# A change to a kernel

A Trainium2 kernel in raw Bass. Each change is traced through the code before it is run; then its result is given, and at the end why.

## The inputs

From the reference program:

~~~python
kernel_name = 'mk_perceiver_d2_seqx_r8_4ee57b'
~~~

The reference program's inputs, by name, type and shape:

~~~text
x: float32 [16, 64, 256]
ctx_512: float32 [16, 128, 64]
L0_xattn_Wq: float32 [2048, 256]
L0_xattn_w_kc_q: float32 [16, 128, 192]
L0_xattn_w_kc_kv: float32 [16, 128, 64]
L0_xattn_W_qr: float32 [16, 192, 64]
L0_xattn_W_kr: float32 [16, 64, 64]
L0_xattn_Wo: float32 [256, 2048]
L0_attn_c_attn_w: float32 [256, 768]
L0_attn_c_attn_b: float32 [768]
L0_attn_c_proj_w: float32 [256, 256]
L0_attn_c_proj_b: float32 [256]
L0_attn_cam_gate: float32 [128]
L0_attn_cam_w0: float32 [1]
L0_attn_cam_w1: float32 [1]
L0_ffn_w_gate: float32 [1024, 256]
L0_ffn_w_up: float32 [1024, 256]
L0_ffn_w_down: float32 [256, 1024]
L0_ffn_ln_weight: float32 [1024]
L1_xattn_Wq: float32 [2048, 256]
L1_xattn_w_kc_q: float32 [16, 128, 192]
L1_xattn_w_kc_kv: float32 [16, 128, 64]
L1_xattn_W_qr: float32 [16, 192, 64]
L1_xattn_W_kr: float32 [16, 64, 64]
L1_xattn_Wo: float32 [256, 2048]
L1_attn_W_Q: float32 [16, 256, 128]
L1_attn_b_Q: float32 [16, 128]
L1_attn_W_K: float32 [16, 256, 128]
L1_attn_b_K: float32 [16, 128]
L1_attn_W_V: float32 [16, 256, 128]
L1_attn_b_V: float32 [16, 128]
L1_attn_W_O: float32 [16, 128, 256]
L1_attn_b_O: float32 [256]
L1_ffn_w_gating: float32 [2, 256, 1024]
L1_ffn_w_linear: float32 [1024, 256]
~~~

## The kernel

This version passes the check below. Parts that the changes do not touch are left out, as marked.

~~~python
from contextlib import ExitStack
import numpy as np
import concourse.bass as bass
from concourse import mybir
ALU = mybir.AluOpType
ACT = mybir.ActivationFunctionType
AX = mybir.AxisListType
F32 = mybir.dt.float32
F16 = mybir.dt.float16
BF16 = mybir.dt.bfloat16
F8 = mybir.dt.float8e4
P = 128
B, S, D = 16, 64, 256
L, DC, DCQ, R, K = 128, 64, 192, 64, 128
H = 16
# ... lines 16 to 18 left out
TH = TILES // 2
# ... lines 20 to 26 left out
BIG = 3.0e38
# ... lines 28 to 31 left out
def wait(eng, sem, value):
    if isinstance(value, int) and value <= 0:
        return
    eng.wait_ge(sem, value)
def settle(eng, n, passed):
    if not isinstance(n, int):
        eng.sem_inc(passed)
def accumulate(nc, out, factors):
    last = len(factors) - 1
    for n, (lhs, rhs) in enumerate(factors):
        mm = nc.tensor.matmul(out, lhs, rhs, start=(n == 0), stop=(n == last))
    return mm
def split_factors(hi, lo, other_hi, other_lo):
    return [(hi, other_hi), (hi, other_lo), (lo, other_hi)]
# ... lines 46 to 48 left out
    normed, turned = g.sem(f"{tag}_normed"), g.sem(f"{tag}_turned")
# ... lines 50 to 61 left out
        rows = slice(*groups[q])
# ... lines 63 to 66 left out
        rows = slice(*groups[q])
# ... lines 68 to 75 left out
    def transpose(pe, k):
        pe.wait_ge(normed, 2 * k + 2)
        wait(pe, hi_done if store else lo_done, k - 1)
        for j in range(2):
            for c in range(CC):
                mm = nc.tensor.transpose(turn[k % 2][:, c, j, :], m.all_xn[:, 2 * k + j, c * P:(c + 1) * P],
                                         m.ident[:])
        mm.then_inc(turned, 1)
# ... lines 84 to 113 left out
    ln.statistics, ln.scale, ln.lows = statistics, scale, lows
# ... lines 115 to 132 left out
        for out, first, table in ((m.kv2[:, :, 0, :], kv[:], cos),
                                  (crossed[:, :, 0:hd], kv[:, :, hd:DC], sin[:, :, 0:hd]),
                                  (crossed[:, :, hd:DC], kv[:, :, 0:hd], sin[:, :, hd:DC])):
# ... lines 136 to 141 left out
    bank = [g.bank[k][:] for k in (6, 7)]
# ... lines 143 to 175 left out
    HD = P // 2
    def high(act, n, u, half):
        act.wait_ge(done, products * (2 * n + half + 1))
        src = g.bank[first_bank + half][:].rearrange("p (b s) -> p b s", b=BH)
# ... lines 180 to 184 left out
        src = g.bank[first_bank + half][:].rearrange("p (b s) -> p b s", b=BH)
# ... lines 186 to 194 left out
    raw = own.enter_context(nc.sbuf_tensor("raw_attn", [P, CC, 3 * D], F32))
    loaded, stepped = g.sem("attn_loaded"), g.sem("attn_stepped")
    def load(eng):
        eng.dma_start(raw[:], a["l0_attn_w"]).then_inc(loaded, 16)
        for dst, name in ((m.attn_proj, "l0_proj_w"), (m.qk_bias, "l0_qk_bias"), (m.cam_gate, "l0_gate_vec")):
            eng.dma_start(dst[:], a[name]).then_inc(g.l0_loaded, 16)
        for dst, name in ((m.v_bias, "l0_v_bias"), (m.proj_bias, "l0_proj_bias"), (m.cam_w0, "l0_w0"),
                          (m.cam_w1, "l0_w1"), (m.ln_weight, "l0_ln_weight")):
            n = dst.shape[1]
            eng.dma_start(dst[:], a[name].rearrange("(a n) -> a n", a=1).broadcast_to([P, n]))\
                .then_inc(g.l0_loaded, 16)
        eng.dma_start(m.mask[:], a["pair_mask"]).then_inc(g.l0_loaded, 16)
        eng.dma_start(m.ident_h[:], a["ident_h"]).then_inc(g.l0_loaded, 16)
# ... lines 208 to 214 left out
    prep.load, prep.split = load, split
# ... lines 216 to 223 left out
    inverse = own.enter_context(nc.sbuf_tensor("ffn_inverse", [P, 3], F32))
# ... lines 225 to 242 left out
        after(nc.gpsimd.tensor_tensor(out=inverse[:], in0=m.ffn_mean[:], in1=minus_one[:], op=ALU.pow))
# ... lines 244 to 256 left out
        def sb(name, shape, dt):
            return own.enter_context(nc.sbuf_tensor(name, shape, dt))
# ... lines 259 to 265 left out
        loaded = [g.sem(f"p0_loaded{u}") for u in range(2)]
# ... lines 267 to 282 left out
        block = own.enter_context(nc.Block())
# ... lines 284 to 297 left out
            def step(n, u, i, more):
                wait(sp, m_done, n - 1)
                wait(sp, o_done, n - 1)
                for dst, name in ((wqr, "l0_wqr"), (wkr, "l0_wkr"), (wkcq, "l0_wkcq"), (wq, "l0_wq"),
                                  (wkv, "l0_wkv"), (wo, "l0_wo")):
                    sp.dma_start(dst[u][:], a[name][n]).then_inc(loaded[u], 16)
                if isinstance(n, int) and n == 1:
                    keys.sync(sp)
                    prep.load(sp)
# ... lines 307 to 350 left out
            def step(n, u, i, more):
                v = 1 - u
                if more:
                    multiply_a(n + 1, v, i + u)
                project(n, u, 0)
                if more:
                    multiply_b(n + 1, v)
                    multiply_o(n + 1, v)
                    multiply_m(n + 1, v)
                project(n, u, 1)
                if isinstance(n, int) and n in KEY_GROUPS:
                    keys.tensor(pe, KEY_GROUPS[n])
# ... lines 363 to 386 left out
            def step(n, u, i, more):
                v = 1 - u
                if more:
                    keep_a(n + 1)
                lat.high(act, n, u, 0)
                if more:
                    keep_b(n + 1)
                    keep_o(n + 1)
                    keep_m(n + 1, v)
                lat.high(act, n, u, 1)
                if isinstance(n, int) and n in KEY_GROUPS:
                    keys.scalar(act, KEY_GROUPS[n])
# ... lines 399 to 410 left out
            def step(n, u, i, more):
                lat.low(dve, n, u, 0)
                if more:
                    keep_m(n + 1, 1 - u)
                lat.low(dve, n, u, 1)
                if isinstance(n, int) and n in KEY_GROUPS:
                    keys.vector(dve, KEY_GROUPS[n])
# ... lines 418 to 425 left out
        def sb(name, shape, dt):
            return own.enter_context(nc.sbuf_tensor(f"{tag}_{name}", shape, dt))
        probs = [sb(f"probs{u}", [P, PAIRS, L], F32) for u in range(2)]
        probs_t = [sb(f"probs_t{u}", [P, PAIRS, P], F32) for u in range(2)]
        keys = [sb(f"keys{u}", [P, DC], F32) for u in range(2)]
        ctx_t = sb("ctx_t", [P, PAIRS, 2, S], F32)
        neg_max = [sb(f"neg_max{u}", [P, PAIRS], F32) for u in range(2)]
        total = [sb(f"total{u}", [P, PAIRS], F32) for u in range(2)]
        inverse = [sb(f"inverse{u}", [P, PAIRS], F32) for u in range(2)]
        scored, maxed, exped = g.sem(f"{tag}_scored"), g.sem(f"{tag}_maxed"), g.sem(f"{tag}_exped")
        inverted, normed = g.sem(f"{tag}_inverted"), g.sem(f"{tag}_normed")
        turned, turn_kept = g.sem(f"{tag}_turned"), g.sem(f"{tag}_turn_kept")
        keys_kept, mixed, mix_kept = g.sem(f"{tag}_keys"), g.sem(f"{tag}_mixed"), g.sem(f"{tag}_mix_kept")
        out_done, added = g.sem(f"{tag}_out"), g.sem(f"{tag}_added")
        ln = normalise_steps(nc, g, f"{tag}_ln", groups=((0, TH), (TH, TILES - 1), (TILES - 1, TILES)))
        score_bank = [g.bank[k][:].rearrange("p (n l) -> p n l", n=HP) for k in (0, 1)]
        turn_bank = [g.bank[k][:].rearrange("p (n l) -> p n l", n=HP) for k in (2, 3)]
        mix_bank, out_bank = [g.bank[4][:], g.bank[6][:]], g.bank[5][:, 0:D]
        block = own.enter_context(nc.Block())
# ... lines 445 to 448 left out
        def tile_loop(eng, step, after=lambda i: None):
# ... lines 450 to 502 left out
            def step(i, head, middle, tail):
                for u in range(2):
                    j = 2 * i + u
                    if head:
                        for q in range(2):
                            act.wait_ge(maxed, 2 * j + q + 1)
                            wait(act, turned, 2 * j + q - 3)
                            for n in range(q * HP, (q + 1) * HP):
                                e = nc.scalar.activation(probs[u][:, n, :], score_bank[q][:, n - q * HP, :],
                                                         ACT.Exp, bias=neg_max[u][:, n:n + 1],
                                                         accum_out=total[u][:, n:n + 1])
                            e.then_inc(exped, 1)
# ... lines 515 to 518 left out
            def step(i, head, middle, tail):
                for u in range(2):
                    j = 2 * i + u
                    if head:
                        wait(pool, mixed, j - 1)
                        nc.gpsimd.tensor_copy(keys[u][:], m.kv2[:, j, 0, :]).then_inc(keys_kept, 1)
                    if head:
                        for q in range(2):
                            at = slice(q * HP, (q + 1) * HP)
                            pool.wait_ge(inverted, 2 * j + q + 1)
                            nc.gpsimd.tensor_tensor(
                                out=probs[u][:, at, :], in0=probs[u][:, at, :],
                                in1=inverse[u][:, at].unsqueeze(2).broadcast_to([P, HP, L]),
                                op=ALU.mult).then_inc(normed, 1)
# ... lines 533 to 584 left out
def self_attention_cam(nc, g):
    m = g.m
    SCALE = 1.0 / float(np.sqrt(D // H))
    with ExitStack() as own:
        def sb(name, shape, dt=F32):
            return own.enter_context(nc.sbuf_tensor(f"sa_{name}", shape, dt))
        qk = [sb(f"qk{u}", [P, 4, P]) for u in range(2)]
        v = [sb(f"v{u}", [P, D]) for u in range(2)]
        masked = [sb(f"masked{w}", [P, P]) for w in range(2)]
        probs = [sb(f"probs{w}", [P, P]) for w in range(2)]
        probs_t = [sb(f"probs_t{w}", [P, P]) for w in range(2)]
        neg_max = [sb(f"neg_max{w}", [P, 1]) for w in range(2)]
        total = [sb(f"total{w}", [P, 1]) for w in range(2)]
        inverse = [sb(f"inverse{w}", [P, 1]) for w in range(2)]
# ... lines 599 to 601 left out
        qk_done, v_done = g.sem("sa_qk_done"), g.sem("sa_v_done")
        qk_kept, v_kept = g.sem("sa_qk_kept"), g.sem("sa_v_kept")
        scored = [g.sem(f"sa_scored{w}") for w in range(2)]
        maxed = [g.sem(f"sa_maxed{w}") for w in range(2)]
        exped = [g.sem(f"sa_exped{w}") for w in range(2)]
        inverted = [g.sem(f"sa_inverted{w}") for w in range(2)]
        normed = [g.sem(f"sa_normed{w}") for w in range(2)]
        turned = [g.sem(f"sa_turned{w}") for w in range(2)]
        turn_kept = [g.sem(f"sa_turn_kept{w}") for w in range(2)]
        cam_done, cam_tanh, cam_kept = g.sem("sa_cam_done"), g.sem("sa_cam_tanh"), g.sem("sa_cam_kept")
        mixed, mix_kept = g.sem("sa_mixed"), g.sem("sa_mix_kept")
        out_done, added, biased = g.sem("sa_out"), g.sem("sa_added"), g.sem("sa_biased")
        weighed = g.sem("sa_weighed")
        qk_bank = g.bank[0][:].rearrange("p (k n) -> p k n", k=4)
        v_bank, out_bank = g.bank[1][:, 0:D], g.bank[5][:, 0:D]
        score_bank = [g.bank[2][:, w * P:(w + 1) * P] for w in range(2)]
        turn_bank = [g.bank[3][:, 0:P], g.bank[6][:, 0:P]]
        cam_bank = g.bank[4][:, 0:P]
        mix_bank = g.bank[7][:, 0:D].rearrange("p (c n) -> p c n", c=CC)
        prep = ternary_weight_steps(nc, g, own)
        block = own.enter_context(nc.Block())
# ... lines 623 to 639 left out
        def _(pe):
# ... lines 641 to 644 left out
            def project_qk(i):
                wait(pe, qk_kept, i)
                for k in range(4):
                    factors = []
# ... lines 649 to 653 left out
            def project_v(i):
                wait(pe, v_kept, i)
                factors = []
# ... lines 657 to 701 left out
        def _(act):
# ... lines 703 to 706 left out
            def softmax_exp(w, t):
                act.wait_ge(maxed[w], t + 1)
                wait(act, turned[w], t)
                nc.scalar.activation(probs[w][:], masked[w][:], ACT.Exp, bias=neg_max[w][:], scale=-1.0,
                                     accum_out=total[w][:]).then_inc(exped[w], 1)
# ... lines 712 to 715 left out
            def step(i, u, head, tail, ahead):
# ... lines 717 to 725 left out
                if head:
                    act.wait_ge(cam_done, i + 1)
                    wait(act, scored[1], i - 1)
                    nc.scalar.activation(cam[u][:], cam_bank, ACT.Tanh,
                                         scale=m.cam_gate[:]).then_inc(cam_tanh, 1)
# ... lines 731 to 797 left out
def ternary_ffn(nc, g):
    m = g.m
    FT, TWOS = FFN // P, TILES // 2
    with ExitStack() as own:
        def sb(name, shape, dt=F32):
            return own.enter_context(nc.sbuf_tensor(f"tf_{name}", shape, dt))
# ... lines 804 to 822 left out
        down_done, added = g.sem("tf_down"), g.sem("tf_added")
# ... lines 824 to 828 left out
        block = own.enter_context(nc.Block())
# ... lines 830 to 888 left out
        def _(act):
# ... lines 890 to 892 left out
            def silu(t):
                for q in range(2):
                    act.wait_ge(gated, 2 * t + q + 1)
                    wait(act, multiplied, 2 * (t - 2) + q + 1)
                    nc.scalar.activation(gate[t % 2][:, q, :], gate_bank[q], ACT.Silu,
                                         scale=gate_scale[:, t:t + 1]).then_inc(silued, 1)
# ... lines 899 to 902 left out
            def sum_squares(t):
                act.wait_ge(multiplied, 2 * t + 2)
                wait(act, squared, t)
                nc.scalar.activation(square[:], h[t // 2 % 2][:, t % 2, :], ACT.Square,
                                     accum_out=squares[:, t:t + 1]).then_inc(squared, 1)
# ... lines 908 to 918 left out
        def _(dve):
# ... lines 920 to 981 left out
            def add(t):
# ... lines 983 to 1012 left out
def cross_project_rotary(nc, g):
    m, a = g.m, g.a
    NCH = 2 * DCQ // P
    with ExitStack() as own:
        def sb(name, shape, dt=F32):
            return own.enter_context(nc.sbuf_tensor(f"r1_{name}", shape, dt))
# ... lines 1019 to 1027 left out
        loaded = g.r1_loaded
        tables, cleared = g.sem("r1_tables"), g.sem("r1_cleared")
# ... lines 1030 to 1039 left out
        LOADS, HD = 6, P // 2
        BLOCKS = ((0, 0, P, 0), (1, 0, HD, 0), (1, HD, P, 1), (2, 0, P, 1))
        ln = normalise_steps(nc, g, "ln1")
        block = own.enter_context(nc.Block())
# ... lines 1044 to 1050 left out
            def step(n, u, i, more):
                for k in range(STEPS):
                    pool.wait_ge(turned_high, STEPS * n + k + 1)
                    wait(pool, big_used, STEPS * n + k - 2)
                    nc.gpsimd.tensor_tensor(out=turned_lo[k % NCH][:], in0=turned_q[k % NCH][:],
                                            in1=turned_hi[k % NCH][:], op=ALU.subtract).then_inc(turned_low, 1)
# ... lines 1057 to 1061 left out
            def step(n, u, i, more):
                if isinstance(n, int) and n < 2:
                    return
                sp.wait_ge(g_done, n - 1)
                sp.wait_ge(a_done, n - 1)
                sp.wait_ge(o_done, n - 1)
                load_rotary_pair(nc, g, sp, n, u)
            pair_loop(sp, step)
        @block.tensor
        def _(pe):
# ... lines 1072 to 1080 left out
            def multiply_a(n, u):
                wait(pe, a_kept, n)
                for k in range(2):
                    at = k * DCQ // 2
# ... lines 1085 to 1096 left out
            def big(n, u, k):
                half, c = k // NCH, k % NCH
# ... lines 1099 to 1101 left out
                factors = []
                for q in range(CC):
                    xs = [x[:, q, half * TH:(half + 1) * TH, :] for x in (m.xt_hi, m.xt_lo)]
# ... lines 1105 to 1107 left out
            def fold(n, u, k):
                half, c = k // NCH, k % NCH
                if c == 0:
                    wait(pe, lat.lo_done, 2 * (2 * n + half - 1))
                pe.wait_ge(turned_low, STEPS * n + k + 1)
                factors = []
# ... lines 1114 to 1145 left out
        def _(act):
            def keep_g(n, u):
                act.wait_ge(g_done, n + 1)
                wait(act, big_done, 2 * NCH * (n - 1))
                for c in range(CC):
                    nc.scalar.activation(big_hi[u][:, c, :], g_bank[c], ACT.Copy).then_inc(g_hi, 1)
            def keep_a(n, u):
                act.wait_ge(a_done, n + 1)
                wait(act, big_used, STEPS * (n - 1))
                if isinstance(n, int) and n < 2:
                    act.wait_ge(cleared, 4)
# ... lines 1157 to 1160 left out
            def keep_o(n):
                act.wait_ge(o_done, n + 1)
                nc.scalar.activation(m.out_mat[:, n, :], o_bank, ACT.Copy).then_inc(o_kept, 1)
            def high(n, k):
                act.wait_ge(rotated, STEPS * n + k + 1)
                wait(act, big_used, STEPS * n + k - 2)
                nc.scalar.activation(turned_hi[k % NCH][:], turned_q[k % NCH][:],
                                     ACT.Copy).then_inc(turned_high, 1)
            def step(n, u, i, more):
                v = 1 - u
                for k in range(STEPS):
                    high(n, k)
                    if k == 1 and not (isinstance(n, int) and n == 0):
                        lat.high(act, n - 1, v, 1)
                    if more and k == 2:
                        keep_g(n + 1, v)
                    if more and k == 3:
                        keep_a(n + 1, v)
                    if k == 4:
                        lat.high(act, n, u, 0)
                        if more:
                            keep_o(n + 1)
# ... lines 1183 to 1189 left out
        def _(dve):
            def keep_g(n, u):
                for c in range(CC):
                    dve.wait_ge(g_hi, CC * n + c + 1)
                    ins = nc.vector.tensor_tensor(big_lo[u][:, c, :], g_bank[c], big_hi[u][:, c, :],
                                                  ALU.subtract)
                ins.then_inc(g_lo, 1)
            def keep_a(n, u):
                dve.wait_ge(a_hi, n + 1)
                for c, lo, hi, h in BLOCKS:
                    cols = slice(h * DC, (h + 1) * DC)
                    ins = nc.vector.tensor_tensor(fold_lo[u][lo:hi, :, c, cols], a_bank[lo:hi, :, c, :],
                                                  fold_hi[u][lo:hi, :, c, cols], ALU.subtract)
                ins.then_inc(a_kept, 1)
            def rotate(n, k):
                dve.wait_ge(big_done, STEPS * n + k + 1)
                wait(dve, turned_low, STEPS * n + k - 2)
                src = big_bank[k % 2][:].rearrange("p (b s) -> p b s", b=BH)
                for w, table in enumerate((qcos, qsin)):
                    ins = nc.vector.tensor_tensor(
                        turned_q[k % NCH][:, w, :].rearrange("p (b s) -> p b s", b=BH), src,
                        table[:, k % NCH, :].unsqueeze(1).broadcast_to([P, BH, S]), ALU.mult)
                ins.then_inc(rotated, 1)
            def step(n, u, i, more):
                v = 1 - u
                for k in range(STEPS):
                    rotate(n, k)
                    if k == 1 and not (isinstance(n, int) and n == 0):
                        lat.low(dve, n - 1, v, 1)
                    if more and k == 2:
                        keep_g(n + 1, v)
                    if more and k == 3:
                        keep_a(n + 1, v)
                lat.low(dve, n, u, 0)
            for q in range(2):
                ln.statistics(dve, q)
            for q in range(2):
                ln.scale(dve, q)
# ... lines 1228 to 1230 left out
            dve.wait_ge(tables, 32)
            pair_loop(dve, step)
            lat.low(dve, PAIRS - 1, 1, 1)
def load_rotary_attention(nc, g, eng):
    m, a = g.m, g.a
    for v in range(2):
        eng.dma_start(m.ra_raw[v][:], a["l1_attn_w"][v]).then_inc(g.ra_loaded[v], 16)
        eng.dma_start(m.ra_bias[v][:], a["l1_attn_b"][v]).then_inc(g.ra_bias_loaded[v], 16)
        eng.dma_start(m.ra_v_bias[v][:], a["l1_attn_bv"][v]).then_inc(g.ra_v_bias_loaded[v], 16)
    for dst, name in ((m.ra_cos, "rcos"), (m.ra_sin, "rsin"), (m.ra_mask, "causal_mask")):
        eng.dma_start(dst[:], a[name]).then_inc(g.ra_tables, 16)
    eng.dma_start(m.ra_out_bias[:], a["l1_attn_bo"].rearrange("(a n) -> a n", a=1).broadcast_to([P, D]))\
        .then_inc(g.ra_tables, 16)
    eng.dma_start(m.ra_wo[:], a["l1_attn_wo"]).then_inc(g.ra_wo_loaded, 16)
def self_attention_rotary(nc, g):
# ... lines 1246 to 1251 stand in the diff
        raw, bias, v_bias, wo = m.ra_raw, m.ra_bias, m.ra_v_bias, m.ra_wo
        cos, sin, mask, out_bias = m.ra_cos, m.ra_sin, m.ra_mask, m.ra_out_bias
        w_hi = [sb(f"w_hi{v}", [P, 3, CC, P], F16) for v in range(2)]
        w_lo = [sb(f"w_lo{v}", [P, 3, CC, P], F16) for v in range(2)]
# ... lines 1256 to 1264 stand in the diff
        neg_max = [sb(f"neg_max{f}", [P, TH]) for f in range(2)]
        total = [sb(f"total{f}", [P, TH]) for f in range(2)]
        inverse = [sb(f"inverse{f}", [P, TH]) for f in range(2)]
        loaded, bias_loaded, v_bias_loaded, tables = g.ra_loaded, g.ra_bias_loaded, g.ra_v_bias_loaded, g.ra_tables
        biased, w_split = g.sem("ra_biased"), g.sem("ra_split")
# ... lines 1270 to 1333 stand in the diff
                                        op=ALU.subtract).then_inc(w_split, 1)
            split_low(0, 0)
            pool.wait_ge(tables, 64)
# ... lines 1337 to 1343 stand in the diff
                    for k in range(2):
                        pool.wait_ge(crossing, 2 * n + k + 1)
                        nc.gpsimd.tensor_tensor(out=direct[e][k][:], in0=direct[e][k][:],
                                                in1=crossed[k][:], op=ALU.add).then_inc(roped, 1)
# ... lines 1348 to 1358 stand in the diff
                    nc.gpsimd.tensor_tensor(out=wo_lo[:, heads, :], in0=wo[:, heads, :], in1=wo_hi[:, heads, :],
                                            op=ALU.subtract).then_inc(wo_low, 1)
# ... lines 1361 to 1414 stand in the diff
                    pe.wait_ge(turn_kept, n - 1)
# ... lines 1416 to 1444 stand in the diff
                    for t in range(TH):
                        ins = nc.scalar.activation(probs[1 - e][:, t, :], masked[1 - e][:, t, :], ACT.Exp,
                                                   bias=neg_max[1 - e][:, t:t + 1], scale=-1.0,
                                                   accum_out=total[1 - e][:, t:t + 1])
                    ins.then_inc(exped, 1)
                if project:
                    act.wait_ge(v_done, n + 1)
                    wait(act, mixed, n - 3)
# ... lines 1453 to 1463 stand in the diff
                    nc.scalar.activation(wo_hi[:, heads, :], wo[:, heads, :], ACT.Copy).then_inc(wo_high, 1)
            split_high(0, 0, 1)
# ... lines 1466 to 1473 stand in the diff
                src = qk_bank[k][:].rearrange("p (b s) -> p b s", b=BH)
                for dst, lo, out_lo, table, rows in (
                        (direct[e][k], 0, 0, cos, P), (crossed[k], HD, 0, sin, HD),
# ... lines 1477 to 1512 stand in the diff
                    dve.wait_ge(exped, n)
                    wait(dve, normed, n - 2)
# ... lines 1515 to 1522 stand in the diff
def gated_ffn_fp8(nc, g):
    m, a = g.m, g.a
    FT = FFN // P
    with ExitStack() as own:
        def sb(name, shape, dt=F32):
            return own.enter_context(nc.sbuf_tensor(f"gf_{name}", shape, dt))
        w8 = [sb("gate_w8", [P, CC, FFN], F8), sb("up_w8", [P, CC, FFN], F8), sb("down_w8", [P, FT, D], F8)]
        x8 = sb("x8", [P, CC, TILES, P], F8)
        gate = [sb(f"gate{q}", [P, 512], BF16) for q in range(2)]
        gate_act = [sb(f"gate_act{u}", [P, 2, 512], BF16) for u in range(2)]
        up = [sb(f"up{u}", [P, 2, 512], BF16) for u in range(2)]
        h = [sb(f"h{u}", [P, 2, 512], BF16) for u in range(2)]
        h8 = [sb(f"h8{u}", [P, FT, P], F8) for u in range(2)]
        down = [sb(f"down{u}", [P, D], BF16) for u in range(2)]
        cast = g.sem("gf_cast")
# ... lines 1538 to 1540 left out
        down_done, down_kept, added = g.sem("gf_down"), g.sem("gf_down_kept"), g.sem("gf_added")
        stored = g.sem("gf_stored")
        def store_x8(turn, k):
            return nc.scalar.activation(x8[:, :, 2 * k:2 * k + 2, :], turn, ACT.Copy, saturate=False)
# ... lines 1545 to 1549 left out
        block = own.enter_context(nc.Block())
        def tile_loop(eng, step):
            for i in range(TILES + 4):
                step(i, i % 2)
        def has(i, behind):
            return 0 <= i - behind < TILES
        @block.sync
        def _(sp):
            def step(i, u):
                if has(i, 4):
                    sp.wait_ge(added, i - 3)
                    sp.dma_start(a["out"].rearrange("(t p) d -> t p d", p=P)[i - 4], m.x[:, i - 4, :])\
                        .then_inc(stored, 16)
# ... lines 1563 to 1597 left out
        def _(act):
            def step(i, u):
                v = 1 - u
                if has(i, 0):
                    for q in range(2):
                        act.wait_ge(upped, 2 * i + q + 1)
                        wait(act, multiplied, 2 * (i - 2) + q + 1)
                        nc.scalar.activation(up[u][:, q, :], up_bank[q], ACT.Copy).then_inc(up_kept, 1)
                        act.wait_ge(gate_kept, 2 * i + q + 1)
                        nc.scalar.activation(gate_act[u][:, q, :], gate[q][:],
                                             ACT.Gelu_apprx_tanh).then_inc(gelued, 1)
                if has(i, 3):
                    act.wait_ge(down_done, i - 2)
                    wait(act, added, i - 4)
                    nc.scalar.activation(down[v][:], down_bank, ACT.Copy).then_inc(down_kept, 1)
# ... lines 1613 to 1619 left out
        def _(dve):
            def step(i, u):
# ... lines 1622 to 1632 left out
                if has(i, 1):
                    for q in range(2):
# ... lines 1635 to 1637 left out
                        nc.vector.tensor_tensor(h[v][:, q, :], gate_act[v][:, q, :], up[v][:, q, :],
                                                ALU.mult).then_inc(multiplied, 1)
                if has(i, 4):
                    dve.wait_ge(down_kept, i - 3)
                    nc.vector.tensor_tensor(m.x[:, i - 4, :], m.x[:, i - 4, :], down[u][:],
                                            ALU.add).then_inc(added, 1)
            ln.vector(dve)
            tile_loop(dve, step)
def build_program(nc, a):
    with ExitStack() as ctx:
        def sb(name, shape, dt=F32):
            return ctx.enter_context(nc.sbuf_tensor(name, shape, dt))
        bank = [ctx.enter_context(nc.psum_tensor(f"bank{k}", [P, 512], F32)) for k in range(8)]
        m = Fields()
        m.x = sb("x_res", [P, TILES, D])
        m.xt_hi, m.xt_lo = sb("xt_hi", [P, CC, TILES, P], F16), sb("xt_lo", [P, CC, TILES, P], F16)
        m.kcos, m.ksin = sb("kcos_sb", [P, DC]), sb("ksin_sb", [P, DC])
        m.ident, m.ident_h = sb("ident_sb", [P, P]), sb("ident_h_sb", [P, P], BF16)
# ... lines 1656 to 1668 left out
        g.m, g.a, g.bank = m, a, bank
        layer_sems = []
        def sem(name):
            layer_sems.append(nc.alloc_semaphore(name=name))
            return layer_sems[-1]
        g.sem = sem
        g.fixed = g.sem("fixed")
        g.passed = ctx.enter_context(nc.semaphore("passed"))
        g.r1_loaded = [ctx.enter_context(nc.semaphore(f"r1_loaded{u}")) for u in range(2)]
        g.ra_loaded = [ctx.enter_context(nc.semaphore(f"ra_loaded{v}")) for v in range(2)]
        g.ra_bias_loaded = [ctx.enter_context(nc.semaphore(f"ra_bias_loaded{v}")) for v in range(2)]
        g.ra_v_bias_loaded = [ctx.enter_context(nc.semaphore(f"ra_v_bias_loaded{v}")) for v in range(2)]
        g.ra_tables, g.ra_wo_loaded = (ctx.enter_context(nc.semaphore(f"ra_{n}")) for n in ("tables", "wo_loaded"))
        g.gf_loaded = ctx.enter_context(nc.semaphore("gf_loaded"))
        with ExitStack() as layer:
            def lb(name, shape, dt=F32):
                return layer.enter_context(nc.sbuf_tensor(f"l0_{name}", shape, dt))
# ... lines 1686 to 1688 left out
            m.v_bias, m.proj_bias = lb("v_bias", [P, D]), lb("proj_bias", [P, D])
            m.cam_gate, m.cam_w0, m.cam_w1 = lb("cam_gate", [P, 1]), lb("cam_w0", [P, 1]), lb("cam_w1", [P, 1])
            m.ln_weight, m.mask = lb("ln_weight", [P, FFN]), lb("mask", [P, P])
# ... lines 1692 to 1695 left out
            m.q_stack = layer.enter_context(nc.sbuf_tensor("l0_q_stack", [P, B, H, S], F16))
# ... lines 1697 to 1705 left out
        m.ra_bias, m.ra_v_bias = ([sb(f"ra_{n}{v}", [P, w]) for v in range(2)] for n, w in (("bias", 2), ("v_bias", 1)))
        m.ra_cos, m.ra_sin, m.ra_mask = sb("ra_cos", [P, S]), sb("ra_sin", [P, S]), sb("ra_mask", [P, P])
        m.ra_out_bias, m.ra_wo = sb("ra_out_bias", [P, D]), sb("ra_wo", [P, H, D])
        with ExitStack() as layer:
            m.q_stack = layer.enter_context(nc.sbuf_tensor("l1_q_stack", [P, B, H, S], F16))
# ... lines 1711 to 1716 left out
def shape_tables():
    def angles(n, dim):
        inv = (1.0 / np.float32(10000.0) ** (np.arange(0, dim, 2, dtype=np.float32) / np.float32(dim)))
        return np.arange(n, dtype=np.float32)[:, None] * inv.astype(np.float32)[None, :]
    half = DC // 2
    block = np.arange(P) // S
    pair_mask = np.where(block[:, None] == block[None, :], 0.0, -1e30).astype(np.float32)
    kv = np.repeat(angles(L, DC), 2, axis=1)
    ksin = np.sin(kv)
    ksin[:, :half] *= -1.0
    feature = np.arange(2 * DCQ) % DCQ
    q = np.repeat(angles(S, DCQ), 2, axis=1)
    qsin = np.roll(np.sin(q), DCQ // 2, axis=1)
    qsin[:, DCQ // 2:] *= -1.0
    qcos, qsin = (t.astype(np.float32)[:, feature].T.reshape(-1, P, S).transpose(1, 0, 2)
                  for t in (np.cos(q), qsin))
    r = np.concatenate([angles(S, P)] * 2, axis=1).T
# ... lines 1734 to 1741 stand in the diff
            "ident": np.eye(P, dtype=np.float32), "pair_mask": pair_mask,
            "ident_h": np.eye(P, dtype=mybir.dt.np(BF16)), "kcos": np.cos(kv).astype(np.float32),
            "ksin": ksin.astype(np.float32)}
def chunks(w):
    w = np.asarray(w)
    return w.reshape(-1, P, w.shape[1]).transpose(1, 0, 2)
def laid_out(inputs):
    arrays = {}
    def put(name, a):
        arrays[name] = np.ascontiguousarray(a)
    put("x", np.asarray(inputs["x"]).reshape(B * S, D))
    put("ctx", np.asarray(inputs["ctx_512"]))
    n2 = (PAIRS, 2)
    w = {k: np.asarray(inputs[f"L0_xattn_{k}"]) for k in ("Wq", "w_kc_q", "w_kc_kv", "W_qr", "W_kr", "Wo")}
    put("l0_wq", w["Wq"].reshape(*n2, K, D).transpose(0, 2, 1, 3))
# ... lines 1757 to 1763 left out
    bias = np.asarray(inputs["L0_attn_c_attn_b"])
    put("l0_qk_bias", bias[:2 * D].reshape(4, P).T)
    put("l0_v_bias", bias[2 * D:])
# ... lines 1767 to 1806 left out
~~~

## The check

Each version is built for the chip and then run in the instruction-level simulator with its race detector on. The run must end, and the outputs must be finite and agree with the reference within bounds. A version can fail by a data race, a semaphore race, a deadlock, NaN or inf, wrong values, a read of memory that it has not written, or a refusal by the build. The simulator fills memory that was never written with NaN and refuses most reads of bytes that still belong to an earlier tile. The race detector takes semaphore waits and drains, with what follows from them, as order. Queue order serves between TensorE's matmuls and transposes, except in the row-tile case below; on another engine it does not order a compute instruction's write after an earlier compute instruction's read, whatever the distance. It also counts as data races, when nothing orders them, two engines on one PSUM bank and 32-partition quadrant, reads included; two matmuls from different row tiles of one tiling mode into one bank and quadrant; and two Pool instructions in which different Q7 cores both read or both write the same 16 partitions, the cores being counted from each operand's start partition. A wait on an engine's compute instruction covers its earlier compute instructions. Most reads of SBUF or PSUM bytes last written under another tensor's name are refused, padding included.

## Change 1, to the kernel above

~~~diff
--- before.py
+++ after.py
@@ -1246,6 +1246,7 @@
     m, a = g.m, g.a
     SCALE = 1.0 / float(np.sqrt(P))
     HD = P // 2
+    TP = TH // 2
     with ExitStack() as own:
         def sb(name, shape, dt=F32):
             return own.enter_context(nc.sbuf_tensor(f"ra_{name}", shape, dt))
@@ -1256,9 +1257,9 @@
         direct = [[sb(f"direct{f}{k}", [P, TH, P]) for k in range(2)] for f in range(2)]
         crossed = [sb(f"crossed{k}", [P, TH, P]) for k in range(2)]
         v_sb = [sb(f"v{f}", [P, TH, P]) for f in range(4)]
-        masked = [sb(f"masked{f}", [P, TH, P]) for f in range(2)]
-        probs = [sb(f"probs{f}", [P, TH, P]) for f in range(2)]
-        probs_t = sb("probs_t", [P, TH, P])
+        masked = [sb(f"masked{f}", [P, TH, S]) for f in range(2)]
+        probs = [sb(f"probs{f}", [P, TH, S]) for f in range(2)]
+        probs_t = sb("probs_t", [P, TH, 2, S])
         z_hi = [sb(f"z_hi{f}", [P, TH, P], F16) for f in range(2)]
         z_lo = [sb(f"z_lo{f}", [P, TH, P], F16) for f in range(2)]
         wo_hi, wo_lo = sb("wo_hi", [P, H, D], F16), sb("wo_lo", [P, H, D], F16)
@@ -1270,64 +1271,62 @@
         w_high = g.sem("ra_w_high")
         qk_done, v_done, v_kept = g.sem("ra_qk_done"), g.sem("ra_v_done"), g.sem("ra_v_kept")
         crossing, roped = g.sem("ra_crossing"), g.sem("ra_roped")
-        scored, maxed, exped = g.sem("ra_scored"), g.sem("ra_maxed"), g.sem("ra_exped")
+        scored, limited, maxed = g.sem("ra_scored"), g.sem("ra_limited"), g.sem("ra_maxed")
+        exped = g.sem("ra_exped")
         inverted, normed = g.sem("ra_inverted"), g.sem("ra_normed")
-        turned, turn_kept = g.sem("ra_turned"), g.sem("ra_turn_kept")
+        turned, turn_kept, cleared = g.sem("ra_turned"), g.sem("ra_turn_kept"), g.sem("ra_cleared")
         mixed, z_high, mix_kept = g.sem("ra_mixed"), g.sem("ra_z_high"), g.sem("ra_mix_kept")
         wo_high, wo_low = g.sem("ra_wo_high"), g.sem("ra_wo_low")
         HQ = H // 4
-        out_done, added = g.sem("ra_out"), g.sem("ra_added")
+        summed, added = g.sem("ra_summed"), g.sem("ra_added")
         qk_bank = [g.bank[0], g.bank[1]]
         v_bank = g.bank[2][:].rearrange("p (t n) -> p t n", t=TH)
-        score_bank = g.bank[3][:].rearrange("p (t n) -> p t n", t=TH)
-        turn_bank = g.bank[4][:].rearrange("p (t n) -> p t n", t=TH)
+        score_bank = g.bank[3][:, 0:TH * S].rearrange("p (t n) -> p t n", t=TH)
+        turn_bank = g.bank[4][:, 0:TH * S]
         mix_bank = g.bank[5][:]
         out_bank = [g.bank[k][:].rearrange("p (t n) -> p t n", t=2) for k in (6, 7)]
         block = own.enter_context(nc.Block())
         UNITS = 2 * H
         def unit_loop(eng, step):
             for n in range(4):
-                step(n, n % 4, 0)
-            with eng.Fori(1, UNITS // 4 - 1) as i:
+                step(n, n % 4, 0, 0)
+            with eng.Fori(1, H // 4) as i:
                 for f in range(4):
-                    step(4 * i + f, f, i)
-            for n in range(UNITS - 4, UNITS + 3):
-                step(n, n % 4, n // 4)
+                    step(4 * i + f, f, i, 0)
+            for n in range(H, H + 4):
+                step(n, n % 4, n // 4, 1)
+            with eng.Fori(H // 4 + 1, UNITS // 4) as i:
+                for f in range(4):
+                    step(4 * i + f, f, i, 1)
+            for n in range(UNITS, UNITS + 3):
+                step(n, n % 4, n // 4, 1)
         def stages(n):
             if not isinstance(n, int):
                 return True, True, True, True
             return n < UNITS, 1 <= n <= UNITS, 2 <= n <= UNITS + 1, n >= 3
         @block.sync
         def _(sp):
-            def load(h, v):
+            def load(n, v, head):
                 w = 1 - v
-                if not isinstance(h, int) or h < H:
+                if not isinstance(n, int) or n < UNITS:
                     sp.wait_ge(loaded[v], 16)
-                    sp.wait_ge(w_split, h - 1)
-                    sp.dma_start(raw[v][:], a["l1_attn_w"][h]).then_inc(loaded[v], 16)
-                if not isinstance(h, int) or 3 <= h <= H:
+                    sp.wait_ge(w_split, n - 1)
+                    sp.dma_start(raw[v][:], a["l1_attn_w"][head(0)]).then_inc(loaded[v], 16)
+                if not isinstance(n, int) or 3 <= n <= UNITS:
                     sp.wait_ge(bias_loaded[w], 16)
-                    sp.wait_ge(crossing, 4 * (h - 2))
-                    sp.dma_start(bias[w][:], a["l1_attn_b"][h - 1]).then_inc(bias_loaded[w], 16)
-                if not isinstance(h, int) or h >= 4:
+                    sp.wait_ge(crossing, 2 * n - 4)
+                    sp.dma_start(bias[w][:], a["l1_attn_b"][head(1)]).then_inc(bias_loaded[w], 16)
+                if not isinstance(n, int) or n >= 4:
                     sp.wait_ge(v_bias_loaded[v], 16)
-                    sp.wait_ge(mix_kept, 2 * (h - 3))
-                    sp.dma_start(v_bias[v][:], a["l1_attn_bv"][h - 2]).then_inc(v_bias_loaded[v], 16)
-            for h in (2, 3):
-                load(h, h % 2)
-            with sp.Fori(2, H // 2) as i:
-                for v in range(2):
-                    load(2 * i + v, v)
-            for h in (H, H + 1):
-                load(h, h % 2)
+                    sp.wait_ge(mix_kept, n - 3)
+                    sp.dma_start(v_bias[v][:], a["l1_attn_bv"][head(2)]).then_inc(v_bias_loaded[v], 16)
+            for n in range(2, UNITS + 2):
+                load(n, n % 2, lambda behind: (n - behind) % H)
             for k, name in enumerate(("l1_gate", "l1_up", "l1_down")):
                 sp.dma_start(m.gf_raw[:, k, :], a[name]).then_inc(g.gf_loaded, 16)
-        def next_head(n, f, i):
-            if f % 2 or (isinstance(n, int) and n // 2 + 1 >= H):
-                return None
-            return (2 * i + 1, 1, i + 1) if f == 0 else (2 * i + 2, 0, i + 2)
         @block.gpsimd
         def _(pool):
+            nc.gpsimd.memset(probs_t[:], 0.0).then_inc(cleared, 1)
             def split_low(h, v):
                 pool.wait_ge(w_high, h + 1)
                 nc.gpsimd.tensor_tensor(out=w_lo[v][:], in0=raw[v][:], in1=w_hi[v][:],
@@ -1337,7 +1336,7 @@
             nc.gpsimd.tensor_tensor(out=m.x[:], in0=m.x[:],
                                     in1=out_bias[:].unsqueeze(1).broadcast_to([P, TILES, D]),
                                     op=ALU.add).then_inc(biased, 1)
-            def step(n, f, i):
+            def step(n, f, i, half):
                 project, score, mix, out = stages(n)
                 e = f % 2
                 if project:
@@ -1348,11 +1347,10 @@
                 if score:
                     pool.wait_ge(inverted, n)
                     nc.gpsimd.tensor_tensor(out=probs[1 - e][:], in0=probs[1 - e][:],
-                                            in1=inverse[1 - e][:].unsqueeze(2).broadcast_to([P, TH, P]),
+                                            in1=inverse[1 - e][:].unsqueeze(2).broadcast_to([P, TH, S]),
                                             op=ALU.mult).then_inc(normed, 1)
-                following = next_head(n, f, i)
-                if following:
-                    split_low(*following[:2])
+                if not isinstance(n, int) or n + 1 < UNITS:
+                    split_low(n + 1, 1 - e)
                 if isinstance(n, int) and n < 4:
                     heads = slice(n * HQ, (n + 1) * HQ)
                     pool.wait_ge(wo_high, n + 1)
@@ -1361,54 +1359,64 @@
             unit_loop(pool, step)
         @block.tensor
         def _(pe):
-            def project_to(n, v, rows, k):
+            def project_to(n, e, rows, k):
                 wait(pe, crossing, 2 * n + k - 1)
                 factors = []
                 for c in range(CC):
                     xs = [x[:, c, rows, :] for x in (m.xt_hi, m.xt_lo)]
-                    factors += split_factors(w_hi[v][:, k, c, :], w_lo[v][:, k, c, :], *xs)
+                    factors += split_factors(w_hi[e][:, k, c, :], w_lo[e][:, k, c, :], *xs)
                 accumulate(nc, qk_bank[k][:], factors).then_inc(qk_done, 1)
-            def step(n, f, i):
+            def output(n, e, half):
+                pe.wait_ge(mix_kept, n - 2)
+                pe.wait_ge(wo_low, 1 if isinstance(n, int) and n < 4 else 4)
+                first, last = (isinstance(n, int) and (n - 3) % H == at for at in (0, H - 1))
+                if first:
+                    wait(pe, added, 2 * (n // H))
+                head = (n - 3) % H if isinstance(n, int) else n - 3 - half * H
+                for q in range(TP):
+                    for k in range(2):
+                        hi, lo = (z[1 - e][:, 2 * q + k, :] for z in (z_hi, z_lo))
+                        factors = split_factors(hi, lo, wo_hi[:, head, :], wo_lo[:, head, :])
+                        for j, (lhs, rhs) in enumerate(factors):
+                            mm = nc.tensor.matmul(out_bank[q][:, k, :], lhs, rhs,
+                                                  start=(first and k == 0 and j == 0),
+                                                  stop=(last and j == len(factors) - 1), skip_group_check=True)
+                mm.then_inc(summed, 1)
+            def step(n, f, i, half):
                 project, score, mix, out = stages(n)
-                e, v = f % 2, f // 2
-                rows = slice(e * TH, (e + 1) * TH)
+                e = f % 2
+                rows = slice(half * TH, (half + 1) * TH)
                 if project:
-                    if e == 0:
-                        pe.wait_ge(w_split, 2 * i + v + 1)
-                    project_to(n, v, rows, 0)
+                    pe.wait_ge(w_split, n + 1)
+                    project_to(n, e, rows, 0)
                 if score:
                     pe.wait_ge(roped, 2 * n)
-                    wait(pe, maxed, n - 1)
+                    wait(pe, limited, n - 1)
                     for t in range(TH):
-                        mm = nc.tensor.matmul(score_bank[:, t, :], direct[1 - e][0][:, t, :],
-                                              direct[1 - e][1][:, t, :], start=True, stop=True)
+                        for b in range(2):
+                            at, k = slice(b * S, (b + 1) * S), t % 2
+                            mm = nc.tensor.matmul(score_bank[k * HD:(k + 1) * HD, t - k + b, :], direct[1 - e][0][:, t, at],
+                                                  direct[1 - e][1][:, t, at], start=True, stop=True)
                     mm.then_inc(scored, 1)
                 if project:
-                    project_to(n, v, rows, 1)
+                    project_to(n, e, rows, 1)
                 if mix:
                     pe.wait_ge(normed, n - 1)
                     wait(pe, turn_kept, n - 2)
-                    for t in range(TH):
-                        mm = nc.tensor.transpose(turn_bank[:, t, :], probs[e][:, t, :], m.ident[:])
+                    for q in range(TP):
+                        mm = nc.tensor.transpose(turn_bank[:, q * P:(q + 1) * P],
+                                                 probs[e][:, 2 * q:2 * q + 2, :].rearrange("p t n -> p (t n)"),
+                                                 m.ident[:])
                     mm.then_inc(turned, 1)
                 if out:
-                    pe.wait_ge(mix_kept, n - 2)
-                    pe.wait_ge(wo_low, 1 if isinstance(n, int) and n < 4 else 4)
-                    head = out_head(n, f, i)
-                    for q in range(2):
-                        wait(pe, added, 2 * (n - 4) + q + 1)
-                        for t in range(2):
-                            mm = accumulate(nc, out_bank[q][:, t, :], split_factors(
-                                z_hi[1 - e][:, 2 * q + t, :], z_lo[1 - e][:, 2 * q + t, :],
-                                wo_hi[:, head, :], wo_lo[:, head, :]))
-                        mm.then_inc(out_done, 1)
+                    output(n, e, half)
                 if project:
                     wait(pe, v_kept, n)
                     for t in range(TH):
                         factors = []
                         for c in range(CC):
-                            xs = [x[:, c, e * TH + t, :] for x in (m.xt_hi, m.xt_lo)]
-                            factors += split_factors(*xs, w_hi[v][:, 2, c, :], w_lo[v][:, 2, c, :])
+                            xs = [x[:, c, half * TH + t, :] for x in (m.xt_hi, m.xt_lo)]
+                            factors += split_factors(*xs, w_hi[e][:, 2, c, :], w_lo[e][:, 2, c, :])
                         mm = accumulate(nc, v_bank[:, t, :], factors)
                     mm.then_inc(v_done, 1)
                 if mix:
@@ -1416,29 +1424,29 @@
                     wait(pe, mix_kept, n - 2)
                     for t in range(TH):
                         mm = nc.tensor.matmul(mix_bank[:, t * P:(t + 1) * P], v_sb[(f + 2) % 4][:, t, :],
-                                              probs_t[:, t, :], start=True, stop=True)
+                                              probs_t[:, t, :, :].rearrange("p b s -> p (b s)"),
+                                              start=True, stop=True)
                     mm.then_inc(mixed, 1)
-            def out_head(n, f, i):
-                if isinstance(n, int):
-                    return (n - 3) // 2
-                return 2 * i - 1 + (f - 1) // 2 if f else 2 * i - 2
             unit_loop(pe, step)
         @block.scalar
         def _(act):
+            act.wait_ge(cleared, 1)
             def split_high(h, v, trips):
                 act.wait_ge(loaded[v], 16 * trips)
-                wait(act, v_done, 2 * (h - 1))
+                wait(act, v_done, h - 1)
                 nc.scalar.activation(w_hi[v][:], raw[v][:], ACT.Copy).then_inc(w_high, 1)
-            def step(n, f, i):
+            def step(n, f, i, half):
                 project, score, mix, out = stages(n)
                 e = f % 2
-                following = next_head(n, f, i)
-                if following:
-                    split_high(*following)
+                if not isinstance(n, int) or n + 1 < UNITS:
+                    split_high(n + 1, 1 - e, 2 * i + (f + 1) // 2 + 1)
                 if mix:
                     act.wait_ge(turned, n - 1)
                     wait(act, mixed, n - 2)
-                    nc.scalar.activation(probs_t[:], turn_bank, ACT.Copy).then_inc(turn_kept, 1)
+                    for b in range(2):
+                        at = slice(b * HD, (b + 1) * HD)
+                        ins = nc.scalar.activation(probs_t[at, :, b, :], turn_bank[at].rearrange("p (a s) -> p a s", a=TH), ACT.Copy)
+                    ins.then_inc(turn_kept, 1)
                 if score:
                     act.wait_ge(maxed, n)
                     wait(act, turned, n - 2)
@@ -1453,11 +1461,10 @@
                     nc.scalar.activation(v_sb[f][:], v_bank, ACT.Copy).then_inc(v_kept, 1)
                 if mix:
                     act.wait_ge(mixed, n - 1)
-                    wait(act, out_done, 2 * (n - 3))
-                    v, heads = ((f + 2) % 4) // 2, i + (1 if f >= 2 else 0)
-                    act.wait_ge(v_bias_loaded[v], 16 * heads)
-                    nc.scalar.activation(z_hi[e][:], mix_bank.rearrange("p (t n) -> p t n", t=TH),
-                                         ACT.Identity, bias=v_bias[v][:]).then_inc(z_high, 1)
+                    wait(act, summed, n - 3)
+                    act.wait_ge(v_bias_loaded[e], 16 * (2 * i + f // 2))
+                    nc.scalar.activation(z_hi[e][:].rearrange("p t n -> p (t n)"), mix_bank,
+                                         ACT.Identity, bias=v_bias[e][:]).then_inc(z_high, 1)
                 if isinstance(n, int) and n < 4:
                     act.wait_ge(g.ra_wo_loaded, 16)
                     heads = slice(n * HQ, (n + 1) * HQ)
@@ -1466,8 +1473,8 @@
             unit_loop(act, step)
         @block.vector
         def _(dve):
-            def rope(n, e, v, i, k):
-                dve.wait_ge(bias_loaded[v], 16 * (i + 1))
+            def rope(n, e, trips, k):
+                dve.wait_ge(bias_loaded[e], 16 * trips)
                 dve.wait_ge(qk_done, 2 * n + k + 1)
                 wait(dve, scored, n - 1)
                 wait(dve, roped, 2 * n + k - 1)
@@ -1477,36 +1484,31 @@
                         (crossed[k], 0, HD, sin, HD)):
                     ins = nc.vector.scalar_tensor_tensor(
                         dst[out_lo:out_lo + rows].rearrange("p t (b s) -> p (t b) s", b=2),
-                        src[lo:lo + rows], bias[v][lo:lo + rows, k:k + 1],
+                        src[lo:lo + rows], bias[e][lo:lo + rows, k:k + 1],
                         table[lo:lo + rows].unsqueeze(1).broadcast_to([rows, BH, S]),
                         ALU.add, ALU.mult)
                 ins.then_inc(crossing, 1)
-            def step(n, f, i):
+            def step(n, f, i, half):
                 project, score, mix, out = stages(n)
-                e, v = f % 2, f // 2
+                e = f % 2
                 if project:
-                    rope(n, e, v, i, 0)
+                    rope(n, e, 2 * i + f // 2 + 1, 0)
                 if score:
-                    for t in range(TH):
-                        if t == 0:
-                            wait(dve, exped, n - 2)
-                            dve.wait_ge(tables, 64)
-                            dve.wait_ge(scored, n)
-                            settle(dve, n, g.passed)
-                        ins = nc.vector.tensor_tensor_reduce(
-                            out=masked[1 - e][:, t, :], in0=score_bank[:, t, :], in1=mask[:],
-                            scale=-SCALE, scalar=BIG, op0=ALU.add, op1=ALU.min,
-                            accum_out=neg_max[1 - e][:, t:t + 1])
-                    ins.then_inc(maxed, 1)
+                    wait(dve, exped, n - 2)
+                    dve.wait_ge(tables, 64)
+                    dve.wait_ge(scored, n)
+                    nc.vector.scalar_tensor_tensor(masked[1 - e][:], score_bank, -SCALE,
+                                                   mask[:, 0:S].unsqueeze(1).broadcast_to([P, TH, S]),
+                                                   ALU.mult, ALU.add).then_inc(limited, 1)
+                    dve.wait_ge(limited, n)
+                    nc.vector.tensor_reduce(neg_max[1 - e][:], masked[1 - e][:], AX.X, ALU.min).then_inc(maxed, 1)
                 if project:
-                    rope(n, e, v, i, 1)
-                if out:
-                    u = 1 - e
-                    for q in range(2):
-                        dve.wait_ge(biased, 1)
-                        dve.wait_ge(out_done, 2 * (n - 3) + q + 1)
-                        at = slice(u * TH + 2 * q, u * TH + 2 * q + 2)
-                        wait(dve, added, 2 * (n - 4) + q + 1)
+                    rope(n, e, 2 * i + f // 2 + 1, 1)
+                if isinstance(n, int) and n >= 3 and (n - 3) % H == H - 1:
+                    dve.wait_ge(biased, 1)
+                    dve.wait_ge(summed, n - 2)
+                    for q in range(TP):
+                        at = slice((n - 3) // H * TH + 2 * q, (n - 3) // H * TH + 2 * q + 2)
                         nc.vector.tensor_tensor(m.x[:, at, :], m.x[:, at, :], out_bank[q],
                                                 ALU.add).then_inc(added, 1)
                 if score:
@@ -1515,8 +1517,8 @@
                     nc.vector.reciprocal(inverse[1 - e][:], total[1 - e][:]).then_inc(inverted, 1)
                 if mix:
                     dve.wait_ge(z_high, n - 1)
-                    nc.vector.scalar_tensor_tensor(z_lo[e][:], mix_bank.rearrange("p (t n) -> p t n", t=TH),
-                                                   v_bias[((f + 2) % 4) // 2][:], z_hi[e][:],
+                    nc.vector.scalar_tensor_tensor(z_lo[e][:].rearrange("p t n -> p (t n)"), mix_bank,
+                                                   v_bias[e][:], z_hi[e][:].rearrange("p t n -> p (t n)"),
                                                    ALU.add, ALU.subtract).then_inc(mix_kept, 1)
             dve.wait_ge(tables, 64)
             unit_loop(dve, step)
@@ -1734,8 +1736,7 @@
     rsin = np.sin(r)
     rsin[P // 2:] *= -1.0
     row = np.arange(P)
-    causal = np.where((block[:, None] == block[None, :]) & (row[None, :] <= row[:, None]),
-                      0.0, -1e30).astype(np.float32)
+    causal = np.where(row[None, :] <= (row % S)[:, None], 0.0, 1e30).astype(np.float32)
     return {"qcos": np.ascontiguousarray(qcos), "qsin": np.ascontiguousarray(qsin),
             "rcos": np.ascontiguousarray(np.cos(r)), "rsin": np.ascontiguousarray(rsin),
             "causal_mask": causal,
~~~

### Trace

1. The diff, in order.
 - `TP = TH // 2` is new.
 - `masked`, `probs` become `[P, TH, S]`; `probs_t` becomes `[P, TH, 2, S]`.
 - Semaphores: `limited`, `cleared` and `summed` are added, and `out_done` goes.
 - `score_bank` (bank 3) and `turn_bank` (bank 4) shrink to 256 columns.
 - `unit_loop`: two `Fori` loops, with a `half` argument.
 - Sync: `load` runs per unit, fully unrolled over n = 2..33.
 - Pool: memset of `probs_t`; `split_low(n + 1, 1 - e)` on every unit.
 - Tensor: 64-wide score matmuls, two transposes, output accumulated over heads in banks 6 and 7.
 - Scalar: `split_high` per unit, two half copies into `probs_t`, new `v_bias` counts.
 - Vector: `scalar_tensor_tensor` plus `tensor_reduce`; the residual is added once per half; `settle` is dropped.
 - Host: the mask becomes 0 / +1e30 by `row % S`.

2. Sizes: B*S = 1024, so TILES = 8, TH = 4, TP = 2, H = 16, UNITS = 32. The old loop `Fori(1, UNITS // 4 - 1)` was followed by `range(UNITS - 4, ...)`. With i = 1..6 it covers n = 4..27 and the tail starts at 28, so the end of `Fori` is exclusive. New order: static 0..3, symbolic 4..15, static 16..19, `Fori(5, 8)` symbolic 20..31, static 32..34. No unit is missed or repeated.

3. Score layout. For t=0 (k=0), b=0,1 goes to partitions 0-63, slots 0,1. For t=1 (k=1), slots 0,1 on partitions 64-127. For t=2,3, slots 2,3 in the two halves. All 128 partitions of four 64-wide slots are written. K is 128 for each matmul, so there are no different row tiles. Could one `start=True` clear harm another? Each output is a single matmul that accumulates nothing; the PSUM page of the Trainium skill says only bits are cleared, not data. Closed.

4. Softmax signs. `masked = -SCALE*score + mask`, the masked entries near +1e30; the min gives minus the row maximum. `Exp` with scale -1 and bias `neg_max` gives exp(SCALE*s - max), and masked entries give 0. Partition p holds query p % 64, which is `row % S` in the mask. The instruction has one PSUM input and one SBUF tensor. Closed by `ALU.mult, ALU.add`.

5. Does the reduce read stale `masked`? `dve.wait_ge(limited, n)` stands between them. Scores of the next unit wait for `limited` n-1, which is the previous unit's only read of `score_bank`. Overwriting `masked[1 - e]` waits `exped` n-2, i.e. unit n-3, the last user of that buffer. Closed.

6. Transpose. Input columns are b*64+key of slots 2q, 2q+1; output partition b*64+key, column q*128 + k*64 + query, so block a = 2q+k = t. The copy puts half b into `probs_t[at, :, b, :]`, the block diagonal. Who writes the other blocks? The Pool memset, with `act.wait_ge(cleared, 1)` ahead of Scalar's work; PE's mix waits on `turn_kept`, so the zeros are ordered for it too. Two copies, one increment on the second: the wait covers the earlier. Closed.

7. Output accumulation. n=3: `first` is true, and start is set on k=0, j=0 in each bank. For k=1 the bits are clear, so the first write overwrites. n=4..15: head = n-3 = 1..12. n=16,17,18: heads 13,14,15. At n=18, `last` holds; DVE waits `summed` 16, which PE reaches at that step, and raises `added` to 2. n=19: `first`, PE waits `added` 2. n=20..31: head = n-19 = 1..12; n=32..34: 13..15. Is z overwritten too soon? At step n Scalar waits `summed` n-3, covering unit n-4. Closed.

8. Sync loads. `raw[v]` for unit n waits `w_split` n-1, so unit n-2's split is done. `bias[w]` for unit n-1 waits `crossing` 2n-4, all of unit n-3. `v_bias[v]` for unit n-2 waits `mix_kept` n-3, unit n-4. Bias trips `2 * i + f // 2 + 1` give n//2 + 1, v_bias trips give n//2 for unit n-2. The load of unit n+1 needs `mix_kept` n-3, reached at step n-2, so there is no early cycle. Closed.

9. Weight splits. At step n Scalar runs `split_high(n + 1, 1 - e, 2 * i + (f + 1) // 2 + 1)`. For m = n+1 the trips are m//2 + 1. n=0: m=1, trips 1, 16 against the first load of raw[1]. n=4 (i=1, f=0): m=5, trips 3, and units 1, 3, 5 give 48. n=19 (i=4, f=3): m=20, trips 11, and units 0, 2, ..., 20 are 11 loads. The middle trips agree.

10. Last trip. The guard is `if not isinstance(n, int) or n + 1 < UNITS`. n=31 lies in the second `Fori` (i=7, f=3), where n is symbolic, so the first half of the guard is true. Is `split_high(32, 0, 17)` therefore emitted? Yes: `2*7 + (3+1)//2 + 1` = 17, and `act.wait_ge(loaded[v], 16 * trips)` asks `loaded[0]` for 272.

11. What does `loaded[0]` reach? `load_rotary_attention` gives 16 for unit 0. Sync reloads raw only under `n < UNITS`, with integer n: even n = 2..30, fifteen loads, 240. Total 256. n=32 and 33 skip the raw load. Nothing else printed increments `ra_loaded[0]`. So Scalar waits for 272 and never gets it.

12. Does the rest stand still as well? At step 31 the split comes before the `mix` copy, so `turn_kept` for unit 29 never arrives and PE stops at `pe.wait_ge(turn_kept, n - 1)`. Pool's `split_low(32, 0)` would also wait for `w_high` 33. The old code avoided this: its last four units were static, and `next_head` tested `n // 2 + 1 >= H` on integers. The first loop ends at n=15, whose unit 16 does exist, so only the second loop overruns.

13. Could something fail sooner? `v_done` n before `w_hi[1 - e]` is rewritten covers unit n-1. `probs[1 - e]` waits `turned` n-2, covering unit n-3. The tiles shrink, so space is no concern. The removed `settle` only raised `passed`; lines that might wait on `passed` are left out, and nothing printed here does.

14. Weighing: steps 3 to 9 close, and steps 10 and 11 give a wait of 272 against a final 256, certain on every schedule and reached only at unit step 31. The forecast is a hang in the last trip of the second loop.

Verdict before the run: it deadlocks (chance of passing: 3 in 100).

### Result

The version deadlocked.

~~~text
DeadlockException: Deadlock detected!
simulate(): machine quiescent with 6 timeline(s) still parked — deadlock:
  The program has branches, so an instruction said to be still to come may never run.
  Core 0: ACT is stuck at I-8143 (EventSemaphore, just before kernel.py:1437): ra_loaded0 (Sem104) is 256 and must be >= 272. Everything found on this core that adds to it has run; SP I-6201 (DMACopy, kernel.py:1314) is the last in program order.
  Core 0: DVE is stuck at I-8688 (EventSemaphore, just before kernel.py:1517): ra_exped (Sem164) is 30 and must be >= 31. ACT I-8076 (Activation, kernel.py:1454) adds 1 on each pass of its loop, and ACT is stuck in that loop at I-8143; 4 more instructions would add to it.
  Core 0: PE is stuck at I-7708 (EventSemaphore, just before kernel.py:1426): ra_turn_kept (Sem168) is 29 and must be >= 30. ACT I-8070 (Activation, kernel.py:1448) adds 1 on each pass of its loop, and ACT is stuck in that loop at I-8143; 5 more instructions would add to it.
  Core 0: SP is stuck at I-6225 (DMACopy, kernel.py:1322): ra_mix_kept (Sem172) is 29 and must be >= 30. DVE I-8582 (TensorScalarPtr, kernel.py:1520) adds 1 on each pass of its loop, and DVE is stuck in that loop at I-8688; 5 more instructions would add to it.
  Core 0: PL is stuck at I-6449 (TensorTensor, kernel.py:1349): ra_inverted (Sem165) is 30 and must be >= 31. DVE I-8580 (Reciprocal, kernel.py:1517) adds 1 on each pass of its loop, and DVE is stuck in that loop at I-8688; 4 more instructions would add to it.
~~~

## Trying a fix

Steps 10 and 11 found it: ACT's `ra_loaded0` at 256 against 272 is unit 31's symbolic `split_high(32, 0, 17)`; the other engines starve behind it. Unit 31 must be an integer, so shortening the second `Fori` repairs ACT's guard and Pool's identical one together.

~~~diff
--- before.py
+++ after.py
@@ -1296,8 +1296,8 @@
             for n in range(H, H + 4):
                 step(n, n % 4, n // 4, 1)
-            with eng.Fori(H // 4 + 1, UNITS // 4) as i:
+            with eng.Fori(H // 4 + 1, UNITS // 4 - 1) as i:
                 for f in range(4):
                     step(4 * i + f, f, i, 1)
-            for n in range(UNITS, UNITS + 3):
+            for n in range(UNITS - 4, UNITS + 3):
                 step(n, n % 4, n // 4, 1)
         def stages(n):
~~~

The loop now covers units 20 to 27, and 28 to 34 are static. Unit 30 makes the last split, for unit 31, at 16 trips and 256; unit 31 skips both splits. Static heads for 28 to 31 are 9 to 12, with no `first` or `last`, so sums stay open correctly. Wait counts are unchanged. A race or wrong value in the new score, mask or output code could still be hidden, but the recounted orders hold, so passing is likely. Chance of passing: 83 in 100.

The patched version passed the check.

The run confirms that the integer guard drops the split for unit 32, and that the answers to the doubts in steps 3 to 9 hold in the simulator; the patched version was not run on a chip. It cures the fault: the impossible wait is no longer emitted, and no order is added. It gives up one trip of the hardware loop, units 28 to 31 being unrolled. The first loop needs no mending, as unit 16 exists.

## Why change 1 failed

The rule comes from the code and the message: a wait must not exceed everything that is ever added to its semaphore. The old kernel was protected by its four static last units and by `next_head`, which compared integers there; the change made the last trip symbolic. A chip would hang too (not run there): the debugging page of the Trainium skill lists unsatisfiable semaphore waits as a cause of hangs.

The trace in hindsight. Steps 10 and 11 decided it, and their arithmetic holds. Step 12 rightly foresaw the stall of PE at step 31. The answers to the doubts in steps 3 to 9 are borne out by the patched version, which keeps those lines and passes. Step 13 left the users of `passed` open, since those lines are left out; the patched version also lacks that `settle`, and nothing in the verdict rested on it. Its remark that the tiles shrink holds for `masked` and `probs` only: `probs_t` keeps its size, which leaves the conclusion on space standing.

To carry over. Where a loop body guards look-ahead work with `not isinstance(n, int) or ...`, check the last symbolic trip: work for unit n + 1 is emitted unconditionally there, so compare its semaphore target with the total that the producer's own bounds ever add.
